# A change to a kernel

A Trainium2 kernel in raw Bass. Each change is traced through the code before it is run; then its result is given, and at the end why.

## The inputs

From the reference program:

~~~python
kernel_name = 'mk_perceiver_d2_seqx_r4_1e10bf'
~~~

The reference program's inputs, by name, type and shape:

~~~text
x: float32 [8, 64, 256]
ctx_1024: float32 [8, 1601, 256]
L0_xattn_Wq: float32 [256, 256]
L0_xattn_Wk: float32 [256, 256]
L0_xattn_Wv: float32 [256, 256]
L0_xattn_Wo: float32 [256, 256]
L0_attn_Wq: float32 [256, 256]
L0_attn_Wk: float32 [256, 256]
L0_attn_Wv: float32 [256, 256]
L0_attn_Wo: float32 [256, 256]
L0_attn_bo: float32 [256]
L0_ffn_Wg: float32 [256, 256]
L0_ffn_bg: float32 [256]
L0_ffn_We: float32 [8, 256, 256]
L0_ffn_be: float32 [8, 256]
L1_xattn_Wq: float32 [256, 256]
L1_xattn_bq: float32 [256]
L1_xattn_Wk: float32 [256, 256]
L1_xattn_bk: float32 [256]
L1_xattn_Wv: float32 [256, 256]
L1_xattn_bv: float32 [256]
L1_xattn_Wo: float32 [256, 256]
L1_xattn_bo: float32 [256]
L1_attn_A: float32 [64, 64]
L1_attn_B: float32 [64, 256]
L1_attn_C: float32 [256, 64]
L1_attn_gamma: float32 [256]
L1_attn_beta: float32 [256]
L1_ffn_router_gate: float32 [8, 256]
L1_ffn_w_gate: float32 [8, 1024, 256]
L1_ffn_router_up: float32 [8, 256]
L1_ffn_w_up: float32 [8, 1024, 256]
L1_ffn_router_down: float32 [8, 1024]
L1_ffn_w_down: float32 [8, 256, 1024]
~~~

## The kernel

This version passes the check below. Parts that the changes do not touch are left out, as marked.

~~~python
from contextlib import ExitStack
import concourse.bass as bass
import numpy as np
from concourse import mybir
F32 = mybir.dt.float32
F16 = mybir.dt.float16
U32 = mybir.dt.uint32
ALU = mybir.AluOpType
ACT = mybir.ActivationFunctionType
AX = mybir.AxisListType
P = 128
D = 256
KC = D // P
B = 8
NQ = 64
T = B * NQ
TT = T // P
H = 16
DH = D // H
NP = H // 2
S = 1601
KT = -(-S // P)
HALF = (S + 1) // 2
E = 8
FI = 1024
IT = FI // P
N = 64
BANK = 512
STACK = 96
VW = DH + 1
GROUPS = H // 4
W_SCALE = 256.0
M_SCALE = 64.0
LN_EPS = 1e-5
F32_MAX = 3.4028234663852886e38
CLAMP = 1e6
HALVES = [(0, HALF), (HALF, S - HALF)]
TILE_ROWS = [min(P, S - P * k) for k in range(KT)]
QUARTERS = [(0, HALF - HALF // 2), (HALF - HALF // 2, HALF // 2), (HALF, HALF // 2), (HALF + HALF // 2, HALF // 2)]
QW = QUARTERS[0][1]
V_TILES = [range(2 * v, min(2 * v + 2, KT)) for v in range((KT + 1) // 2)]
K_UNITS, V_UNITS = 8, len(V_TILES)
PROLOGUE_UNITS = ("K0 K1 K2 K3 Q K4 K5 K6 P0 P1 K7 P2 P3 V0 P4 P5 V1 P6 P7 P8 P9 P10 P11 P12 P13 P14 P15 T "
                  "N0 N1 N2 N3").split()
STEP_UNITS = {0: ["V2", "P0", "S", "W"],
# ... lines 46 to 55 left out
              11: ["S", "P13", "N1", "P14", "W"],
              12: ["S", "P15", "N2", "W", "T", "N3"]}
OWN_UNITS = ("V2", "V3", "V4", "V5", "V6")
CTX_STEPS = {4: 0, 6: 1, 8: 2, 10: 3}
LAG = 3
PRING = 5
READ_BY = {"K": ("khi_done", K_UNITS), "N": ("khi_done", K_UNITS), "V": ("v_done", V_UNITS),
           "P": ("max_done", 2 * NP), "T": ("row_done", 1), "O": ("oT_done", 1)}
def place(name, kind):
    if name[0] in "KNV":
        return int(name[1:]) % 2
    return 3 if kind == "prologue" and name[0] == "P" and int(name[1:]) % 2 else 2
def pair_and_half(i):
    return (i // 2, i % 2) if i < NP else (NP // 2 + i % (NP // 2), (i - NP) // (NP // 2))
def exp_buffer(u, k):
    step = KT * u + k
    return step % 4 if step < 16 else (step - 16) % PRING
def steps_back(buffer, u, k):
    at = KT * u + k
    for back in range(1, 2 * KT):
        s = (at - back) % (2 * KT)
        if buffer(s // KT, s % KT) == buffer(u, k):
            return back
    raise AssertionError
def has_unit(kind, name):
    if name in ("S", "W") or name in OWN_UNITS:
        return True
    if name == "O":
        return kind != "first"
    if name[0] == "N":
        return kind in ("first", "inner")
    return kind != "last"
def batches_ahead(kind, name):
    if kind in ("prologue", "end"):
        return 1 if name[0] == "N" else 0
    return 0 if name in OWN_UNITS else {"O": -1, "N": 2}.get(name[0], 1)
def build(nc, d, out):
    with ExitStack() as ctx:
        def sb(stack, name, shape, dt=F32):
            return stack.enter_context(nc.sbuf_tensor(name, shape, dt))
        sems = {}
        def sem(name):
            if name not in sems:
                sems[name] = ctx.enter_context(nc.semaphore(name))
            return sems[name]
        def need(eng, name, value):
            if isinstance(value, int) and value <= 0:
                return
            eng.wait_ge(sem(name), value)
        x = sb(ctx, "x", [P, TT, D])
        oT = sb(ctx, "oT", [P, GROUPS, T])
        wkv32 = sb(ctx, "wkv32", [P, KC, 2, D])
        wkh = [sb(ctx, f"wkh{i}", [P, KC, D], F16) for i in range(2)]
        wkl = [sb(ctx, f"wkl{i}", [P, KC, D], F16) for i in range(2)]
        wvh = [sb(ctx, f"wvh{i}", [P, KC, D], F16) for i in range(2)]
        wvl = [sb(ctx, f"wvl{i}", [P, KC, D], F16) for i in range(2)]
# ... lines 112 to 115 left out
        small = sb(ctx, "small", [P, 24])
        bias = sb(ctx, "bias", [P, 2, 2])
        rows = sb(ctx, "rows", [P, 6, D])
        sel = sb(ctx, "sel", [P, P])
        am = sb(ctx, "am", [N, 6, 2, N])
        half = sb(ctx, "half", [P, TT])
        SM_EVEN, SM_IOTA, SM_MIX = 0, 2, 10
        lnb = {}
        def ln_buffers(stack, tag):
            lnb[tag] = dict(
                xn=sb(stack, f"xn_{tag}", [P, TT, D]), xnT=sb(stack, f"xnT_{tag}", [P, KC, T]),
                h=sb(stack, f"xh_{tag}", [P, KC, T], F16), l=sb(stack, f"xl_{tag}", [P, KC, T], F16),
                st=sb(stack, f"st_{tag}", [P, TT, 6]), mv=sb(stack, f"mv_{tag}", [P, TT, 2]),
                ve=sb(stack, f"ve_{tag}", [P, TT]), rstd=sb(stack, f"rs_{tag}", [P, TT]))
# ... lines 130 to 200 left out
        qs = sb(ctx, "qs", [STACK, NP, B, P], F16)
        qbh = sb(ctx, "qbh", [P, 2, B, 2, NQ], F16)
        qbcur = sb(ctx, "qbcur", [P, 2, P], F16)
        qcur = [sb(ctx, f"qcur{i}", [STACK + 1, NP, P], F16) for i in range(2)]
        ks = [sb(ctx, f"ks{i}", [P, NP, S], F16) for i in range(2)]
        qbl = ks[1][:, 0:2, 0:2 * T].rearrange("p m (b h q) -> p m b h q", b=B, h=2)
        k32 = sb(ctx, "k32", [P, 4, QW])
        kh = sb(ctx, "kh", [P, 2, S], F16)
        kl = sb(ctx, "kl", [P, 2, S], F16)
        v = sb(ctx, "v", [P, KT, H, VW])
        mpart = sb(ctx, "mpart", [P, NP, 2])
        m32 = sb(ctx, "m32", [P, NP])
        m16 = sb(ctx, "m16", [P, NP], F16)
        rinv = sb(ctx, "rinv", [P, GROUPS, NQ])
        osum = sb(ctx, "osum", [P, GROUPS, NQ])
        ps = ctx.enter_context(nc.psum_tensor("ps", [P, 8, BANK], F32))
# ... lines 217 to 219 left out
        block = ctx.enter_context(nc.Block())
        def kind_of(b):
            return {0: "first", B - 2: "next_to_last", B - 1: "last"}.get(b, "inner") if isinstance(b, int) else "inner"
        def units(kind):
            if kind == "prologue":
                return [n for n in PROLOGUE_UNITS if n != "Q"]
            if kind == "end":
                return ["O"]
            return [n for k in range(KT) for n in STEP_UNITS[k] if n not in ("S", "W") and has_unit(kind, n)]
        def last_use(kind, g, name):
            def signal(kind_, g_, n):
                sem_name, per = READ_BY[n[0]]
                return sem_name, per * (g_ + batches_ahead(kind_, n)) + int(n[1:] or 0) + 1
            def shared(names, kind_):
                return [n for n in names if place(n, kind_) == place(name, kind)]
# ... lines 235 to 243 left out
        def heads_by_dim(q):
            return q.rearrange("p (a c) -> p c a", a=H).unsqueeze(3).broadcast_to([P, DH, H, 4])
        def each_batch(eng, layer, body):
            body(0, 0)
            with eng.Fori(0, (B - 4) // 2) as i:
                body(2 * i + 1, 1)
                body(2 * i + 2, 0)
            for b in range(B - 3, B):
                body(b, b % 2)
        @block.sync
        def _(sp):
            def load(dst, src, name):
                sp.dma_start(dst, src).then_inc(sem(name), 16)
            def load_ctx(g, b):
                for h, (k0, w) in enumerate(HALVES):
                    need(sp, "clo_done", 4 * g + 2 * h - 2)
                    load(c32[:, h, :, 0:w], d["ctxT"][b, :, :, k0:k0 + w], f"ctx_in{h}")
            def restack(g, u, mts=(0, 1)):
                for mt in mts:
                    sp.wait_ge(sem("klo_done"), K_UNITS * g + 4 * mt + 4)
                    if mt == mts[0]:
                        need(sp, "main_mm", 2 * KT * (g - 1) + 1)
                    for j in range(4):
                        r, pair = slice(32 * j, 32 * j + 32), 4 * mt + j
                        load(ks[u][0:32, pair, :], kh[r, mt, :], f"stacked{mt}")
                        load(ks[u][32:64, pair, :], kl[r, mt, :], f"stacked{mt}")
                        load(ks[u][64:96, pair, :], kh[r, mt, :], f"stacked{mt}")
            def store_parts(g, u):
                sp.wait_ge(sem("clo_done"), 4 * g + 4)
                for part, c in enumerate((ch, cl)):
                    load(d["cparts"][g, part], c[u][:, :, :], f"parts_stored{u}")
            def load_parts(g, b, u):
                for h in range(2):
                    need(sp, f"parts_in{h}", 32 * (g - B))
                for h, (k0, w) in enumerate(HALVES):
                    sp.wait_ge(sem("v_mm"), V_UNITS * (g - 2) + (4 if h == 0 else V_UNITS))
                    for part, c in enumerate((ch, cl)):
                        load(c[u][:, :, k0:k0 + w], d["cparts"][b, part, :, :, k0:k0 + w], f"parts_in{h}")
            load(x[:, :, :], d["x"], "x_in")
            for layer in range(2):
# ... lines 284 to 302 left out
                if layer == 0:
                    store_parts(0, 0)
                    load_ctx(2, 2)
                    store_parts(1, 1)
                def body(b, u):
                    g = g0 + b
                    ahead = isinstance(b, int) and b >= B - 3
                    lastb = isinstance(b, int) and b == B - 1
                    if not lastb:
                        restack(g + 1, 1 - u, (0,))
                    if layer == 1 and kind_of(b) in ("first", "inner"):
                        load_parts(g + 2, b + 2, u)
                    elif layer == 0 and kind_of(b) in ("next_to_last", "last"):
                        for u_ in range(2):
                            sp.wait_ge(sem(f"parts_stored{u_}"), 32 * ((b + 2 - u_) // 2))
                        load_parts(g + 2, b + 2 - B, u)
                    if not lastb:
                        restack(g + 1, 1 - u, (1,))
                    if layer == 0 and not ahead:
                        load_ctx(g + 3, b + 3)
                    if layer == 0 and kind_of(b) in ("first", "inner"):
                        store_parts(g + 2, u)
# ... lines 325 to 351 left out
        def _(pool):
            def load(dst, src, name):
                pool.dma_start(dst, src).then_inc(sem(name), 16)
            powers = [0]
            def inverse_root(tag):
                powers[0] += 1
                pool.wait_ge(sem("var_ready"), powers[0])
                nc.gpsimd.tensor_tensor(lnb[tag]["rstd"][:, :], lnb[tag]["ve"][:, :], half[:, :], ALU.pow)\
                  .then_inc(sem("rstd_ready"), 1)
            nc.gpsimd.memset(half[:, :], -0.5).then_inc(sem("half_ready"), 1)
            load(small[:, :], d["small"], "const_in")
            load(bias[:, :, :], d["bias"], "const_in")
            load(rows[:, :, :], d["rows"], "const_in")
            load(sel[:, :], d["sel"], "const_in")
            load(am[:, 0, :, :], d["am"], "am_in")
            load(wq[:, :, :], d["wq"][0], "wq_in")
            load(wo[:, :, :], d["wo"][0], "wo_in")
            def cross(layer):
                g0 = B * layer
                nc.gpsimd.memset(v[:, :, :, DH:VW], 1.0).then_inc(sem("v_ones"), 1)
                def klo(g, units):
                    for ku in units:
                        mt, (k0, w) = ku // 4, QUARTERS[ku % 4]
                        pool.wait_ge(sem("khi_done"), K_UNITS * g + ku + 1)
                        need(pool, "klo_done", K_UNITS * g + ku)
                        nc.gpsimd.tensor_tensor(kl[:, mt, k0:k0 + w], k32[:, ku % 4, 0:w], kh[:, mt, k0:k0 + w],
                                                ALU.subtract).then_inc(sem("klo_done"), 1)
                klo(g0, range(8))
                klo(g0 + 1, range(4))
                def body(b, u):
                    g = g0 + b
                    for k in range(KT):
                        for name in STEP_UNITS[k]:
                            if name[0] in "KN" and has_unit(kind_of(b), name):
                                klo(g + batches_ahead("inner", name), [int(name[1])])
                each_batch(pool, layer, body)
            pool.wait_ge(sem("half_ready"), 1)
            inverse_root("mid")
            cross(0)
            pool.wait_ge(sem("x_cross"), 1)
            pool.wait_ge(sem("mid_free"), 1)
            load(aw[:, :, :, :], d["aw"], "aw_in")
            load(fw32[:, :, :], d["fw"], "fw_in")
            load(fb32[:, :], d["fb"], "fw_in")
            load(wg[:, :, :], d["wg"], "wg_in")
            nc.gpsimd.memset(ones16[:, :], 1.0).then_inc(sem("ones16"), 1)
            load(wq[:, :, :], d["wq"][1], "wq_in")
            load(wo[:, :, :], d["wo"][1], "wo_in")
            load(wkv32[:, :, :, :], d["wkv"][1], "wkv1_in")
            for _ in range(3):
                inverse_root("mid")
            pool.wait_ge(sem("mid_done"), 3)
            cross(1)
            pool.wait_ge(sem("x_cross"), 2)
            load(bT[:, :, :], d["bT"], "ssm_in")
            load(cT[:, :], d["cT"], "ssm_in")
# ... lines 408 to 410 left out
            for it in range(IT):
                pool.wait_ge(sem("ihi_done"), it + 1)
                nc.gpsimd.tensor_tensor(il[:, it, :], i32[:, it % 2, :], ih[:, it, :],
                                        ALU.subtract).then_inc(sem("ilo_done"), 1)
        @block.tensor
        def _(pe):
            def mm(o, lhsT, rhs, start, stop, shared=False):
                return nc.tensor.matmul(o, lhsT, rhs, start=start, stop=stop, skip_group_check=shared)
            def use_slot(kind, g, name):
                before = last_use(kind, g, name)
                if before:
                    need(pe, *before)
                return slot[place(name, kind)]
            def input_ready(layer, g, h):
                if layer == 0:
                    pe.wait_ge(sem("clo_done"), 4 * g + 2 * h + 2)
                else:
                    for h_ in range(h + 1):
                        pe.wait_ge(sem(f"parts_in{h_}"), 32 * (g - B + 1))
            def k_unit(layer, g, u, ku, o):
                mt, (k0, w) = ku // 4, QUARTERS[ku % 4]
                input_ready(layer, g, ku % 4 // 2)
                for kc in range(KC):
                    for n, (a, c) in enumerate(((wkh, ch), (wkh, cl), (wkl, ch))):
                        last = mm(o[:, 0:w], a[layer][:, kc, mt * P:mt * P + P], c[u][:, kc, k0:k0 + w],
                                  kc == 0 and n == 0, kc == KC - 1 and n == 2)
                last.then_inc(sem("k_mm"), 1)
            def v_unit(layer, g, u, vu, o):
                input_ready(layer, g, int(P * (V_TILES[vu][-1] + 1) > HALF))
                for i, kt in enumerate(V_TILES[vu]):
                    n = TILE_ROWS[kt]
                    for kc in range(KC):
                        for m, (c, w) in enumerate(((ch, wvh), (ch, wvl), (cl, wvh))):
                            last = mm(o[0:n, D * i:D * i + D], c[u][:, kc, P * kt:P * kt + n], w[layer][:, kc, :],
                                      kc == 0 and m == 0, kc == KC - 1 and m == 2)
                last.then_inc(sem("v_mm"), 1)
            def p_unit(g, i, o):
                j, h = pair_and_half(i)
                k0, w = HALVES[h]
                r, mt = slice(32 * (j % 4), 32 * (j % 4) + 32), j // 4
                if i == 0:
                    pe.wait_ge(sem("qbcur_ready"), g + 1)
                pe.wait_ge(sem("khi_done"), K_UNITS * g + 4 * mt + 2 * h + 2)
                for a0, a1 in ((0, BANK), (BANK, w)):
                    last = mm(o[:, a0:a1], qbcur[r, mt, :], kh[r, mt, k0 + a0:k0 + a1], True, True)
                last.then_inc(sem("p_mm"), 1)
            def t_unit(g, o):
                pe.wait_ge(sem("m_ready"), g + 1)
                for j in range(NP):
                    last = mm(o[0:1, P * j:P * j + P], m16[:, j:j + 1], ident16[:, :], True, True)
                last.then_inc(sem("t_mm"), 1)
            def o_unit(g, o):
                pe.wait_ge(sem("o_copied"), g + 1)
                mm(o[:, 0:GROUPS * NQ], sel[:, :], osum[:, :, :].rearrange("p g q -> p (g q)"), True,
                   True).then_inc(sem("o_mm"), 1)
# ... lines 466 to 480 left out
            def scores(g, u, k):
                n = TILE_ROWS[k]
                if k == 0:
                    pe.wait_ge(sem("qcur_ready"), g + 1)
                    pe.wait_ge(sem("row_done"), g + 1)
                    for mt in range(2):
                        pe.wait_ge(sem(f"stacked{mt}"), 16 * 12 * (g + 1))
                for hb in range(2):
                    need(pe, "exp_done", 2 * KT * g + 2 * k - 1 + hb)
# ... lines 490 to 499 left out
                    pe.wait_ge(sem("v_done"), V_UNITS * g + k // 2 + 1)
                pe.wait_ge(sem("exp_done"), 2 * KT * g + 2 * k + 2)
# ... lines 502 to 507 left out
            def cross(layer):
                g0 = B * layer
                pe.wait_ge(sem("kvw_ready"), layer + 1)
                for name in PROLOGUE_UNITS:
                    if name == "Q":
                        transposes(3 * layer, "mid", 6)
                        pe.wait_ge(sem("wq_in"), 16 * (layer + 1))
                        q_projection(layer)
                        continue
                    run_unit(layer, "prologue", g0, 0, name)
                pe.wait_ge(sem("ones_in"), 32 * (layer + 1))
                pe.wait_ge(sem("pv_clear"), layer + 1)
                def body(b, u):
                    g, kind = g0 + b, kind_of(b)
                    for k in range(KT):
                        for name in STEP_UNITS[k]:
                            if not has_unit(kind, name):
                                continue
                            if name == "S":
                                scores(g, u, k)
                            elif name == "W" and k >= LAG:
                                weigh(g, u, k - LAG)
                            elif name == "W":
                                if kind != "first":
                                    weigh(g - 1, 1 - u, KT + k - LAG)
                            else:
                                run_unit(layer, kind, g, u, name)
                    if kind == "last":
                        for k in range(KT - LAG, KT):
                            weigh(g, u, k)
                        run_unit(layer, "end", g, u, "O")
                each_batch(pe, layer, body)
            def transposes(m, tag, bank=4):
                for t in range(TT):
                    pe.wait_ge(sem("xn_ready"), TT * m + t + 1)
                    for kc in range(KC):
                        last = nc.tensor.transpose(ps[:, bank + kc, P * t:P * t + P], lnb[tag]["xn"][:, t, P * kc:P * kc + P],
                                                   ident[:, :])
                last.then_inc(sem("xnT_mm"), 1)
                pe.wait_ge(sem("xnT_ready"), m + 1)
            def q_projection(layer):
                for mt in range(2):
                    for kc in range(KC):
                        last = mm(ps[:, mt, :], wq[:, kc, P * mt:P * mt + P], lnb["mid"]["xnT"][:, kc, :],
                                  kc == 0, kc == KC - 1)
                last.then_inc(sem("q_mm"), 1)
            def out_projection(layer):
                pe.wait_ge(sem("oT_done"), B * (layer + 1))
                pe.wait_ge(sem("wo_in"), 16 * (layer + 1))
                for t in range(TT):
                    for e in range(GROUPS):
                        last = mm(ps[:, t // 2, D * (t % 2):D * (t % 2) + D], oT[:, e, P * t:P * t + P], wo[:, e, :],
                                  e == 0, e == GROUPS - 1)
                last.then_inc(sem("xo_mm"), 1)
# ... lines 562 to 666 left out
            def scaled_transposes(i):
                pe.wait_ge(sem(f"xc_ready{i % 2}"), i // 2 + 1)
                if i >= 2:
                    pe.wait_ge(sem("xcl_ready"), i - 1)
                for t in range(TT):
                    for kc in range(KC):
                        last = nc.tensor.transpose(ps[:, 4 + 2 * (i % 2) + kc, P * t:P * t + P],
                                                   xc[:, i % 2, t, P * kc:P * kc + P], ident[:, :])
                last.then_inc(sem("xcT_mm"), 1)
            def router_down(it):
                pe.wait_ge(sem("inter"), it + 1)
                last = mm(ps[0:E, 4, :], rdw[:, it, :], i32[:, it % 2, :], it == 0, it == IT - 1)
                last.then_inc(sem("rd_mm"), 1)
# ... lines 680 to 722 left out
        def _(act):
            def copy_T(m, tag, parts=False, bank=4):
                act.wait_ge(sem("xnT_mm"), m + 1)
                nc.scalar.activation(lnb[tag]["xnT"][:, :, :], ps[:, bank:bank + 2, :], ACT.Copy)\
                   .then_inc(sem("xnT_ready"), 1)
                if parts:
                    act.wait_ge(sem("xnT_ready"), m + 1)
                    nc.scalar.activation(lnb[tag]["h"][:, :, :], lnb[tag]["xnT"][:, :, :], ACT.Copy)\
                       .then_inc(sem("xh_ready"), 1)
            def split_kv(layer):
                act.wait_ge(sem(f"wkv{layer}_in"), 16)
                nc.scalar.activation(wkh[layer][:, :, :], wkv32[:, :, 0, :], ACT.Copy, scale=W_SCALE)
                nc.scalar.activation(wvh[layer][:, :, :], wkv32[:, :, 1, :], ACT.Copy, scale=W_SCALE)\
                   .then_inc(sem("kvh_ready"), 1)
            def split_ctx(g, u, i):
                h, kc = i // 2, i % 2
                k0, w = HALVES[h]
                act.wait_ge(sem(f"ctx_in{h}"), 16 * (g + 1))
                need(act, "v_mm", V_UNITS * (g - 2) + (4 if h == 0 else V_UNITS))
                need(act, f"parts_stored{u}", 16 * g - 16 * u)
                nc.scalar.activation(ch[u][:, kc, k0:k0 + w], c32[:, h, kc, 0:w], ACT.Copy).then_inc(sem("chi_done"), 1)
            def after_unit(layer, kind, g, b, u, name):
                letter, i = name[0], int(name[1:] or 0)
                o = slot[place(name, kind)]
                ahead = batches_ahead(kind, name)
                gu = g + ahead
                if letter in "KN":
                    mt, (k0, w) = i // 4, QUARTERS[i % 4]
                    act.wait_ge(sem("k_mm"), K_UNITS * gu + i + 1)
                    need(act, "klo_done", K_UNITS * gu + i - 3)
                    need(act, f"stacked{mt}", 16 * 12 * gu)
                    how = dict(scale=1 / W_SCALE)
                    func = ACT.Copy
                    if layer:
                        func, how["bias"] = ACT.Identity, bias[:, 1, mt:mt + 1]
                    nc.scalar.activation(k32[:, i % 4, 0:w], o[:, 0:w], func, **how).then_inc(sem("k32_done"), 1)
                    nc.scalar.activation(kh[:, mt, k0:k0 + w], o[:, 0:w], func, **how).then_inc(sem("khi_done"), 1)
                elif letter == "V" and layer == 0:
                    kts = V_TILES[i]
                    n = TILE_ROWS[kts[0]]
                    act.wait_ge(sem("v_mm"), V_UNITS * gu + i + 1)
                    need(act, "pv_mm", KT * (gu - 1) + kts[-1] + 1)
                    nc.scalar.activation(v[0:n, kts[0]:kts[-1] + 1, :, 0:DH],
                                         o[0:n, 0:D * len(kts)].rearrange("p (k h d) -> p k h d", h=H, d=DH),
                                         ACT.Copy, scale=1 / W_SCALE).then_inc(sem("v_done"), 1)
                elif letter == "T":
                    uu = (u, 1 - u)[ahead]
                    act.wait_ge(sem("t_mm"), gu + 1)
                    need(act, "main_mm", 2 * KT * (gu - 1))
                    nc.scalar.activation(qcur[uu][STACK:STACK + 1, :, :],
                                         o[0:1, :].rearrange("p (j q) -> p j q", j=NP), ACT.Copy, scale=-1.0)\
                       .then_inc(sem("row_done"), 1)
            def exps(g, u, k):
                n = TILE_ROWS[k]
                need(act, "pv_mm", KT * g + k - steps_back(exp_buffer, u, k) + 1)
                for hb in range(2):
                    act.wait_ge(sem("main_mm"), 2 * KT * g + 2 * k + hb + 1)
                    nc.scalar.activation(p32[0:n, exp_buffer(u, k), BANK * hb:BANK * hb + BANK], ps[0:n, hb, :],
                                         ACT.Exp, scale=DH ** -0.5).then_inc(sem("exp_done"), 1)
            def cross(layer):
                g0 = B * layer
                if layer == 0:
                    for i in range(4):
                        split_ctx(0, 0, i)
                for name in PROLOGUE_UNITS:
                    if name == "Q":
                        copy_T(3 * layer, "mid", bank=6)
                        if layer == 0:
                            for i in range(4):
                                split_ctx(1, 1, i)
                        act.wait_ge(sem("q_mm"), layer + 1)
                        for mt in range(2):
                            if layer:
                                ins = nc.scalar.activation(q32[:, mt, :], ps[:, mt, :], ACT.Identity,
                                                           bias=bias[:, 0, mt:mt + 1])
                            else:
                                ins = nc.scalar.activation(q32[:, mt, :], ps[:, mt, :], ACT.Copy)
                            ins.then_inc(sem("q32_done"), 1)
                        continue
                    after_unit(layer, "prologue", g0, 0, 0, name)
                def body(b, u):
                    g, kind = g0 + b, kind_of(b)
                    for k in range(KT):
                        for name in STEP_UNITS[k]:
                            if name == "S":
                                exps(g, u, k)
                            elif name != "W" and has_unit(kind, name):
                                after_unit(layer, kind, g, b, u, name)
                        if k in CTX_STEPS and layer == 0 and kind in ("first", "inner"):
                            split_ctx(g + 2, u, CTX_STEPS[k])
                    if kind == "last":
                        after_unit(layer, "end", g, b, u, "O")
                each_batch(act, layer, body)
# ... lines 816 to 820 left out
            for t in range(2):
                act.wait_ge(sem("a_qk_mm"), t + 1)
                nc.scalar.activation(a_q[:, t, :, :, :], heads_by_dim(ps[:, t, 0:D]), ACT.Copy)
                nc.scalar.activation(a_k[:, t, :], ps[:, t, D:2 * D], ACT.Copy).then_inc(sem("a_qk"), 1)
            act.wait_ge(sem("fw_in"), 32)
            nc.scalar.activation(fwh[:, :, :], fw32[:, :, :], ACT.Copy, scale=W_SCALE)
            nc.scalar.activation(fbh[:, :], fb32[:, :], ACT.Copy, scale=W_SCALE).then_inc(sem("fwh_ready"), 1)
            act.wait_ge(sem("a_max"), 1)
            for t in range(TT):
# ... lines 830 to 832 left out
            act.wait_ge(sem("a_wT_mm"), 1)
            nc.scalar.activation(a_wT[:, :, :], ps[:, 6:8, :], ACT.Copy).then_inc(sem("a_wT"), 1)
            act.wait_ge(sem("a_m_mm"), 1)
            nc.scalar.activation(a_m[:, :, :], ps[:, 5, :].rearrange("p (t c) -> p t c", t=TT), ACT.Copy)\
# ... lines 837 to 844 left out
            for i in range(TT * E // 2):
                act.wait_ge(sem("f_mm"), i + 1)
                for n in range(2):
# ... lines 848 to 851 left out
                    nc.scalar.activation(f_y[:, q % 4, :], ps[:, 4 + i % 4, D * n:D * n + D], ACT.Relu,
                                         scale=f_w[:, i // 4, e:e + 1]).then_inc(sem("f_r"), 1)
            split_kv(1)
            nc.scalar.nop().then_inc(sem("mid_done"), 1)
            act.wait_ge(sem("mid_done"), 3)
            act.wait_ge(sem("const_in"), 64)
            cross(1)
            copy_T(4, "ssm")
            act.wait_ge(sem("u_mm"), 1)
            nc.scalar.activation(st_s[:, :, :], ps[0:N, 2, :].rearrange("n (b q) -> n b q", b=B), ACT.Copy)\
               .then_inc(sem("scan"), 1)
            for k in range(1, 6):
                act.wait_ge(sem("am_mm"), k)
                nc.scalar.activation(am[:, k, :, :], ps[0:N, 0:2, 0:N], ACT.Copy).then_inc(sem("am_pow"), 1)
            act.wait_ge(sem("y_mm"), 1)
            nc.scalar.activation(g_a[:, :, :], ps[:, 6:8, :].rearrange("p b (t c) -> p (b t) c", t=2), ACT.Gelu)\
# ... lines 868 to 873 left out
            def split_w(w):
                act.wait_ge(sem(f"w_in{w % 3}"), 16 * (w // 3 + 1))
                if w == 2 * IT or w == 2 * IT + 1:
                    act.wait_ge(sem("gu_mm"), w - 1)
                elif w > 2 * IT:
                    act.wait_ge(sem("d_mm"), w - 2 * IT - 1)
                elif w >= 2:
                    act.wait_ge(sem("gu_mm"), w - 1)
                nc.scalar.activation(wh[:, w % 2, :], w32[:, w % 3, :], ACT.Copy, scale=W_SCALE)\
                   .then_inc(sem("whi_done"), 1)
            def exp_gap(n):
                act.wait_ge(sem("r_top"), n + 1)
                lo, hi = (0, 2 * TT) if n == 0 else (2 * TT, 3 * TT)
                nc.scalar.activation(pr[:, lo:hi, 1:2], prt[:, lo:hi, 1:2], ACT.Exp).then_inc(sem("r_exp"), 1)
            def inner(it):
                act.wait_ge(sem("gu_mm"), 2 * it + 1)
                need(act, "inter", it)
                nc.scalar.activation(sg[:, 0, :], ps[:, 2 * (it % 2), :], ACT.Exp, scale=-1 / W_SCALE)\
                   .then_inc(sem("sg"), 1)
                act.wait_ge(sem("inter"), it + 1)
                nc.scalar.activation(ih[:, it, :], i32[:, it % 2, :], ACT.Copy).then_inc(sem("ihi_done"), 1)
            split_w(0)
            split_w(1)
            exp_gap(0)
            def scale_tokens(i):
                r, e = i // E, i % E
                for t in range(TT):
                    ins = nc.scalar.activation(xc[:, 1, t, :], lnb["moe"]["xn"][:, t, :], ACT.Copy,
                                               scale=cmb[:, TT * r + t, e:e + 1])
                ins.then_inc(sem("xc_ready1"), 1)
# ... lines 904 to 920 left out
            act.wait_ge(sem("rd_mm"), IT)
            nc.scalar.activation(ldT[:, :], ps[0:E, 4, :], ACT.Copy).then_inc(sem("ldT_ready"), 1)
            split_w(2 * IT + 1)
            exp_gap(1)
# ... lines 925 to 927 left out
        def _(dve):
            chained, powers = [0], [0]
            def link(ins):
                chained[0] += 1
                ins.then_inc(sem("dve_chain"), 1)
                dve.wait_ge(sem("dve_chain"), chained[0])
            def stats(tag, src):
                st, mv = lnb[tag]["st"], lnb[tag]["mv"]
                for t in range(TT):
                    ins = nc.vector.bn_stats(st[:, t, :], src[:, t, :])
                link(ins)
                for t in range(TT):
                    ins = nc.vector.bn_aggr(mv[:, t, :], st[:, t, :])
                link(ins)
                nc.vector.tensor_scalar(lnb[tag]["ve"][:, :].unsqueeze(2), mv[:, :, 1:2], LN_EPS, None, ALU.add)\
                  .then_inc(sem("var_ready"), 1)
                powers[0] += 1
                dve.wait_ge(sem("rstd_ready"), powers[0])
            def layernorm(tag, src, dst):
                stats(tag, src)
                mv, rstd = lnb[tag]["mv"], lnb[tag]["rstd"]
                for t in range(TT):
                    yield nc.vector.tensor_scalar(dst[:, t, :], src[:, t, :], mv[:, t, 0:1], rstd[:, t:t + 1],
                                                  ALU.subtract, ALU.mult)
            def norm_x(tag):
                for ins in layernorm(tag, x, lnb[tag]["xn"]):
                    ins.then_inc(sem("xn_ready"), 1)
            def split_kv(layer):
                dve.wait_ge(sem("kvh_ready"), layer + 1)
                for n, (hi, lo) in enumerate(((wkh, wkl), (wvh, wvl))):
                    ins = nc.vector.scalar_tensor_tensor(lo[layer][:, :, :], wkv32[:, :, n, :], W_SCALE,
                                                         hi[layer][:, :, :], ALU.mult, ALU.subtract)
                ins.then_inc(sem("kvw_ready"), 1)
            def split_ctx(g, u, i):
                h, kc = i // 2, i % 2
                k0, w = HALVES[h]
                dve.wait_ge(sem("chi_done"), 4 * g + i + 1)
                nc.vector.tensor_tensor(cl[u][:, kc, k0:k0 + w], c32[:, h, kc, 0:w], ch[u][:, kc, k0:k0 + w],
                                        ALU.subtract).then_inc(sem("clo_done"), 1)
            def after_unit(layer, kind, g, b, name):
                letter, i = name[0], int(name[1:] or 0)
                o = slot[place(name, kind)]
                ahead = batches_ahead(kind, name)
                gu = g + ahead
                if letter == "V":
                    kts = V_TILES[i]
                    n = TILE_ROWS[kts[0]]
                    dve.wait_ge(sem("v_mm"), V_UNITS * gu + i + 1)
                    need(dve, "pv_mm", KT * (gu - 1) + kts[-1] + 1)
                    nc.vector.scalar_tensor_tensor(
                        v[0:n, kts[0]:kts[-1] + 1, :, 0:DH],
                        o[0:n, 0:D * len(kts)].rearrange("p (k h d) -> p k h d", h=H, d=DH), 1 / W_SCALE,
                        rows[0:n, 5, :].rearrange("p (h d) -> p h d", h=H).unsqueeze(1)
                        .broadcast_to([n, len(kts), H, DH]), ALU.mult, ALU.add).then_inc(sem("v_done"), 1)
                elif letter == "O":
                    bo = b + ahead
                    dve.wait_ge(sem("o_mm"), gu + 1)
                    nc.vector.reciprocal(rinv[:, :, :], o[:, 0:GROUPS * NQ].rearrange("p (g q) -> p g q", g=GROUPS))\
                      .then_inc(sem("o_inverse"), 1)
                    dve.wait_ge(sem("o_inverse"), gu + 1)
                    nc.vector.tensor_tensor(oT[:, :, bass.ds(NQ * bo, NQ)], osum[:, :, :], rinv[:, :, :], ALU.mult)\
                      .then_inc(sem("oT_done"), 1)
                elif letter == "P":
                    j, h = pair_and_half(i)
                    w = HALVES[h][1]
                    dve.wait_ge(sem("p_mm"), 2 * NP * gu + i + 1)
                    if i == 0:
                        need(dve, "m32_done", gu)
                    nc.vector.reduce_max(mpart[:, j, h:h + 1], o[:, 0:w], AX.X).then_inc(sem("max_done"), 1)
                elif letter == "T":
                    max_ready(gu)
            def max_ready(g):
                dve.wait_ge(sem("max_done"), 2 * NP * (g + 1))
                need(dve, "m_ready", g)
                nc.vector.tensor_tensor(m32[:, :].unsqueeze(2), mpart[:, :, 0:1], mpart[:, :, 1:2], ALU.max)\
                   .then_inc(sem("m32_done"), 1)
                dve.wait_ge(sem("m32_done"), g + 1)
                need(dve, "t_mm", g)
                nc.vector.tensor_scalar(m16[:, :], m32[:, :], 1 / M_SCALE, None, ALU.mult).then_inc(sem("m_ready"), 1)
            def take_high_queries(g, b):
                need(dve, "p_mm", 2 * NP * g)
                nc.vector.tensor_copy(qbcur[:, :, :].rearrange("p m (h q) -> p m h q", h=2), qbh[:, :, b, :, :])\
                  .then_inc(sem("qbcur_ready"), 1)
            def take_queries(g, b, u):
                need(dve, "main_mm", 2 * KT * (g - 1))
                nc.vector.tensor_copy(qcur[u][0:STACK, :, :], qs[:, :, b, :]).then_inc(sem("qcur_ready"), 1)
            def take_sums(g):
                dve.wait_ge(sem("pv_mm"), KT * (g + 1))
                need(dve, "oT_done", g)
                nc.vector.tensor_copy(osum[:, :, :], pvb).then_inc(sem("o_copied"), 1)
            def cross(layer):
                g0 = B * layer
                if layer == 0:
                    for i in range(4):
                        split_ctx(0, 0, i)
                dve.wait_ge(sem("v_ones"), layer + 1)
                for name in PROLOGUE_UNITS:
                    if name == "Q":
                        dve.wait_ge(sem("q32_done"), 2 * (layer + 1))
                        link(nc.vector.tensor_copy(qh[:, :, :], q32[:, :, :]))
                        link(nc.vector.tensor_tensor(ql[:, :, :], q32[:, :, :], qh[:, :, :], ALU.subtract))
                        for dst, src in ((qbh, qh), (qbl, ql)):
                            for side in range(2):
                                ins = nc.vector.tensor_scalar(dst[:, :, :, side, :],
                                                              src[:, :, :].rearrange("p m (b q) -> p m b q", b=B),
                                                              small[:, SM_EVEN + side:SM_EVEN + side + 1], None, ALU.mult)
                        ins.then_inc(sem("qb_ready"), 1)
                        dve.wait_ge(sem("qb_ready"), layer + 1)
                        take_high_queries(g0, 0)
                        continue
                    if name == "T":
                        dve.wait_ge(sem("qs_in"), 16 * 6 * (layer + 1))
                        take_queries(g0, 0, 0)
                    if name[0] in ("PT", "VPT")[layer]:
                        after_unit(layer, "prologue", g0, 0, name)
                    if name == "K3" and layer == 0:
                        for i in range(4):
                            split_ctx(1, 1, i)
                dve.wait_ge(sem("max_done"), 2 * NP * (g0 + 1))
                nc.vector.memset(pvb, 0.0).then_inc(sem("pv_clear"), 1)
                def body(b, u):
                    g, kind = g0 + b, kind_of(b)
                    for k in range(KT):
                        if k == 0 and kind != "last":
                            take_high_queries(g + 1, b + 1)
                        for name in STEP_UNITS[k]:
                            if name == "S":
                                if k == LAG and kind != "first":
                                    take_sums(g - 1)
                                if k == 1 and kind != "last":
                                    take_queries(g + 1, b + 1, 1 - u)
                            elif name[0] in ("PTO", "VPTO")[layer] and has_unit(kind, name):
                                after_unit(layer, kind, g, b, name)
                        if k in CTX_STEPS and layer == 0 and kind in ("first", "inner"):
                            split_ctx(g + 2, u, CTX_STEPS[k])
                    if kind == "last":
                        take_sums(g)
                        after_unit(layer, "end", g, b, "O")
                each_batch(dve, layer, body)
                dve.wait_ge(sem("xo_mm"), layer + 1)
                o = ps[:, 0:2, :].rearrange("p b (t c) -> p (b t) c", t=2)
                link(nc.vector.tensor_tensor(x[:, :, :], x[:, :, :], o, ALU.add))
                if layer:
                    link(nc.vector.tensor_tensor(x[:, :, :], x[:, :, :],
                                                 rows[:, 2:3, :].broadcast_to([P, TT, D]), ALU.add))
                nc.vector.nop().then_inc(sem("x_cross"), 1)
            dve.wait_ge(sem("x_in"), 16)
            norm_x("mid")
            dve.wait_ge(sem("ident_in"), 16)
            nc.vector.tensor_copy(ident16[:, :], ident[:, :]).then_inc(sem("const_ready"), 1)
            split_kv(0)
            dve.wait_ge(sem("const_in"), 64)
            cross(0)
            nc.vector.nop().then_inc(sem("mid_free"), 1)
            norm_x("mid")
            dve.wait_ge(sem("a_v_mm"), 1)
            nc.vector.tensor_copy(a_v[:, :, :], ps[:, 6:8, :].rearrange("p b (t c) -> p (b t) c", t=2))\
              .then_inc(sem("a_v"), 1)
            for t in range(2, TT):
# ... lines 1087 to 1090 left out
            nc.vector.scalar_tensor_tensor(fwl[:, :, :], fw32[:, :, :], W_SCALE, fwh[:, :, :], ALU.mult,
                                           ALU.subtract).then_inc(sem("fw_ready"), 1)
            nc.vector.scalar_tensor_tensor(fbl[:, :], fb32[:, :], W_SCALE, fbh[:, :], ALU.mult,
                                           ALU.subtract).then_inc(sem("fw_ready"), 1)
            dve.wait_ge(sem("a_e_mm"), 1)
            link(nc.vector.reduce_max(a_s[:, 0, :], ps[:, 4, 0:H * TT].rearrange("p (t c) -> p t c", t=TT), AX.X))
# ... lines 1097 to 1125 left out
            link(nc.vector.reduce_max(f_s[:, 2, :], lg[:, :, :], AX.X))
            nc.vector.tensor_scalar(f_s[:, 0, :], f_s[:, 2, :], -1.0, None, ALU.mult).then_inc(sem("f_m"), 1)
            dve.wait_ge(sem("f_e"), 1)
            link(nc.vector.reciprocal(f_s[:, 2, :], f_s[:, 1, :]))
# ... lines 1130 to 1143 left out
            for q in range(TT * E):
                t = q // E
                dve.wait_ge(sem("f_r"), q + 1)
                need(dve, "f_add", q)
                nc.vector.tensor_tensor(x[:, t, :], x[:, t, :], f_y[:, q % 4, :], ALU.add).then_inc(sem("f_add"), 1)
            dve.wait_ge(sem("f_add"), TT * E)
            split_kv(1)
            nc.vector.nop().then_inc(sem("mid_done"), 1)
            norm_x("mid")
            dve.wait_ge(sem("xn_ready"), 4 * TT)
            nc.vector.nop().then_inc(sem("mid_done"), 1)
            cross(1)
            norm_x("ssm")
            for k in range(6):
                back = 1 << k
                dve.wait_ge(sem("scan_mm"), k + 1)
                nc.vector.tensor_tensor(st_s[:, :, back:NQ], st_s[:, :, back:NQ],
                                        ps[0:N, 3, 0:B * (NQ - back)].rearrange("n (b q) -> n b q", b=B),
                                        ALU.add).then_inc(sem("scan"), 1)
            link(nc.vector.memset(g_z[:, :, :], 0.0))
            dve.wait_ge(sem("gelu"), 1)
# ... lines 1165 to 1182 left out
            def split_w(w):
                dve.wait_ge(sem("whi_done"), w + 1)
                nc.vector.scalar_tensor_tensor(wl[:, w % 2, :], w32[:, w % 3, :], W_SCALE, wh[:, w % 2, :],
                                               ALU.mult, ALU.subtract).then_inc(sem("wlo_done"), 1)
            def top2(lo, hi, n):
                for i in range(lo, hi):
                    ins = nc.vector.max(top[:, i, :], lgm[:, i, :])
# ... lines 1190 to 1213 left out
            def scale_tokens(i):
                r, e = i // E, i % E
                if i >= 2:
                    dve.wait_ge(sem("xcT_mm"), i - 1)
                for t in range(TT):
                    ins = nc.vector.tensor_scalar(xc[:, i % 2, t, :], xn[:, t, :], cmb[:, TT * r + t, e:e + 1], None,
                                                  ALU.mult)
                ins.then_inc(sem("xc_ready0"), 1)
            nc.vector.nop().then_inc(sem("cmb_ready"), 1)
            scale_tokens(0)
            for i in range(2 * E):
                dve.wait_ge(sem("xch_ready"), i + 1)
                b_ = 4 + 2 * (i % 2)
                nc.vector.tensor_tensor(xcl[i // E][:, i % E, :, :], ps[:, b_:b_ + 2, :], xch[i // E][:, i % E, :, :],
                                        ALU.subtract).then_inc(sem("xcl_ready"), 1)
                if i % 2 == 0 and i + 2 < 2 * E:
                    scale_tokens(i + 2)
                if i in (E // 2, E):
                    split_w(i // (E // 2))
            for it in range(IT):
# ... lines 1234 to 1244 left out
                nc.vector.scalar_tensor_tensor(i32[:, it % 2, :], u_ps, 1 / (W_SCALE * W_SCALE), sg[:, 1, :],
                                               ALU.mult, ALU.mult).then_inc(sem("inter"), 1)
                if it < IT - 1:
                    split_w(2 * it + 4)
# ... lines 1249 to 1268 left out
    def chunks(w):
        return w.reshape(-1, P, w.shape[1]).transpose(1, 0, 2)
# ... lines 1271 to 1293 left out
    gu = np.stack([a["L1_ffn_w_gate"], a["L1_ffn_w_up"]])
# ... lines 1295 to 1307 left out
def kernel(**inputs):
# ... lines 1309 to 1312 left out
    d = {k: nc.dram_tensor(f"in_{k}", w.shape, mybir.dt.from_np(w.dtype), kind="ExternalInput").ap()
         for k, w in arrays.items()}
    d["scratch"] = nc.dram_tensor("scratch", (B, H, NQ, DH), F32, kind="Internal").ap()
    d["cparts"] = nc.dram_tensor("cparts", (B, 2, P, KC, S), mybir.dt.float16, kind="Internal").ap()
    d["qscratch"] = nc.dram_tensor("qscratch", (2, P, 2, 2 * T), mybir.dt.float16, kind="Internal").ap()
    out = nc.dram_tensor("out", (T, D), F32, kind="ExternalOutput").ap()
# ... lines 1319 to 1322 left out
~~~

## The check

Each version is built for the chip and then run in the instruction-level simulator with its race detector on. The run must end, and the outputs must be finite and agree with the reference within bounds. A version can fail by a data race, a semaphore race, a deadlock, NaN or inf, wrong values, a read of memory that it has not written, or a refusal by the build. The simulator fills memory that was never written with NaN and refuses most reads of bytes that still belong to an earlier tile.

## Change 1, to the kernel above

~~~diff
--- before.py
+++ after.py
@@ -30,6 +30,7 @@
 VW = DH + 1
 GROUPS = H // 4
 W_SCALE = 256.0
+K_SCALE = 16.0
 M_SCALE = 64.0
 LN_EPS = 1e-5
 F32_MAX = 3.4028234663852886e38
@@ -59,7 +60,7 @@
 CTX_STEPS = {4: 0, 6: 1, 8: 2, 10: 3}
 LAG = 3
 PRING = 5
-READ_BY = {"K": ("khi_done", K_UNITS), "N": ("khi_done", K_UNITS), "V": ("v_done", V_UNITS),
+READ_BY = {"K": ("klo_done", K_UNITS), "N": ("klo_done", K_UNITS), "V": ("v_done", V_UNITS),
            "P": ("max_done", 2 * NP), "T": ("row_done", 1), "O": ("oT_done", 1)}
 def place(name, kind):
     if name[0] in "KNV":
@@ -204,7 +205,7 @@
         qcur = [sb(ctx, f"qcur{i}", [STACK + 1, NP, P], F16) for i in range(2)]
         ks = [sb(ctx, f"ks{i}", [P, NP, S], F16) for i in range(2)]
         qbl = ks[1][:, 0:2, 0:2 * T].rearrange("p m (b h q) -> p m b h q", b=B, h=2)
-        k32 = sb(ctx, "k32", [P, 4, QW])
+        bk16 = sb(ctx, "bk16", [P, 2])
         kh = sb(ctx, "kh", [P, 2, S], F16)
         kl = sb(ctx, "kl", [P, 2, S], F16)
         v = sb(ctx, "v", [P, KT, H, VW])
@@ -369,22 +370,6 @@
             def cross(layer):
                 g0 = B * layer
                 nc.gpsimd.memset(v[:, :, :, DH:VW], 1.0).then_inc(sem("v_ones"), 1)
-                def klo(g, units):
-                    for ku in units:
-                        mt, (k0, w) = ku // 4, QUARTERS[ku % 4]
-                        pool.wait_ge(sem("khi_done"), K_UNITS * g + ku + 1)
-                        need(pool, "klo_done", K_UNITS * g + ku)
-                        nc.gpsimd.tensor_tensor(kl[:, mt, k0:k0 + w], k32[:, ku % 4, 0:w], kh[:, mt, k0:k0 + w],
-                                                ALU.subtract).then_inc(sem("klo_done"), 1)
-                klo(g0, range(8))
-                klo(g0 + 1, range(4))
-                def body(b, u):
-                    g = g0 + b
-                    for k in range(KT):
-                        for name in STEP_UNITS[k]:
-                            if name[0] in "KN" and has_unit(kind_of(b), name):
-                                klo(g + batches_ahead("inner", name), [int(name[1])])
-                each_batch(pool, layer, body)
             pool.wait_ge(sem("half_ready"), 1)
             inverse_root("mid")
             cross(0)
@@ -731,7 +716,7 @@
                        .then_inc(sem("xh_ready"), 1)
             def split_kv(layer):
                 act.wait_ge(sem(f"wkv{layer}_in"), 16)
-                nc.scalar.activation(wkh[layer][:, :, :], wkv32[:, :, 0, :], ACT.Copy, scale=W_SCALE)
+                nc.scalar.activation(wkh[layer][:, :, :], wkv32[:, :, 0, :], ACT.Copy, scale=K_SCALE)
                 nc.scalar.activation(wvh[layer][:, :, :], wkv32[:, :, 1, :], ACT.Copy, scale=W_SCALE)\
                    .then_inc(sem("kvh_ready"), 1)
             def split_ctx(g, u, i):
@@ -749,14 +734,13 @@
                 if letter in "KN":
                     mt, (k0, w) = i // 4, QUARTERS[i % 4]
                     act.wait_ge(sem("k_mm"), K_UNITS * gu + i + 1)
-                    need(act, "klo_done", K_UNITS * gu + i - 3)
                     need(act, f"stacked{mt}", 16 * 12 * gu)
-                    how = dict(scale=1 / W_SCALE)
-                    func = ACT.Copy
                     if layer:
-                        func, how["bias"] = ACT.Identity, bias[:, 1, mt:mt + 1]
-                    nc.scalar.activation(k32[:, i % 4, 0:w], o[:, 0:w], func, **how).then_inc(sem("k32_done"), 1)
-                    nc.scalar.activation(kh[:, mt, k0:k0 + w], o[:, 0:w], func, **how).then_inc(sem("khi_done"), 1)
+                        ins = nc.scalar.activation(kh[:, mt, k0:k0 + w], o[:, 0:w], ACT.Identity,
+                                                   bias=bk16[:, mt:mt + 1])
+                    else:
+                        ins = nc.scalar.activation(kh[:, mt, k0:k0 + w], o[:, 0:w], ACT.Copy)
+                    ins.then_inc(sem("khi_done"), 1)
                 elif letter == "V" and layer == 0:
                     kts = V_TILES[i]
                     n = TILE_ROWS[kts[0]]
@@ -778,7 +762,7 @@
                 for hb in range(2):
                     act.wait_ge(sem("main_mm"), 2 * KT * g + 2 * k + hb + 1)
                     nc.scalar.activation(p32[0:n, exp_buffer(u, k), BANK * hb:BANK * hb + BANK], ps[0:n, hb, :],
-                                         ACT.Exp, scale=DH ** -0.5).then_inc(sem("exp_done"), 1)
+                                         ACT.Exp, scale=DH ** -0.5 / K_SCALE).then_inc(sem("exp_done"), 1)
             def cross(layer):
                 g0 = B * layer
                 if layer == 0:
@@ -855,6 +839,7 @@
             nc.scalar.nop().then_inc(sem("mid_done"), 1)
             act.wait_ge(sem("mid_done"), 3)
             act.wait_ge(sem("const_in"), 64)
+            act.wait_ge(sem("bk_ready"), 1)
             cross(1)
             copy_T(4, "ssm")
             act.wait_ge(sem("u_mm"), 1)
@@ -954,8 +939,8 @@
                     ins.then_inc(sem("xn_ready"), 1)
             def split_kv(layer):
                 dve.wait_ge(sem("kvh_ready"), layer + 1)
-                for n, (hi, lo) in enumerate(((wkh, wkl), (wvh, wvl))):
-                    ins = nc.vector.scalar_tensor_tensor(lo[layer][:, :, :], wkv32[:, :, n, :], W_SCALE,
+                for n, (hi, lo, scale) in enumerate(((wkh, wkl, K_SCALE), (wvh, wvl, W_SCALE))):
+                    ins = nc.vector.scalar_tensor_tensor(lo[layer][:, :, :], wkv32[:, :, n, :], scale,
                                                          hi[layer][:, :, :], ALU.mult, ALU.subtract)
                 ins.then_inc(sem("kvw_ready"), 1)
             def split_ctx(g, u, i):
@@ -969,7 +954,14 @@
                 o = slot[place(name, kind)]
                 ahead = batches_ahead(kind, name)
                 gu = g + ahead
-                if letter == "V":
+                if letter in "KN":
+                    mt, (k0, w) = i // 4, QUARTERS[i % 4]
+                    dve.wait_ge(sem("khi_done"), K_UNITS * gu + i + 1)
+                    need(dve, f"stacked{mt}", 16 * 12 * gu)
+                    nc.vector.scalar_tensor_tensor(kl[:, mt, k0:k0 + w], o[:, 0:w],
+                                                   bk16[:, mt:mt + 1] if layer else 0.0, kh[:, mt, k0:k0 + w],
+                                                   ALU.add, ALU.subtract).then_inc(sem("klo_done"), 1)
+                elif letter == "V":
                     kts = V_TILES[i]
                     n = TILE_ROWS[kts[0]]
                     dve.wait_ge(sem("v_mm"), V_UNITS * gu + i + 1)
@@ -1038,7 +1030,7 @@
                     if name == "T":
                         dve.wait_ge(sem("qs_in"), 16 * 6 * (layer + 1))
                         take_queries(g0, 0, 0)
-                    if name[0] in ("PT", "VPT")[layer]:
+                    if name[0] in ("KNPT", "KNVPT")[layer]:
                         after_unit(layer, "prologue", g0, 0, name)
                     if name == "K3" and layer == 0:
                         for i in range(4):
@@ -1056,7 +1048,7 @@
                                     take_sums(g - 1)
                                 if k == 1 and kind != "last":
                                     take_queries(g + 1, b + 1, 1 - u)
-                            elif name[0] in ("PTO", "VPTO")[layer] and has_unit(kind, name):
+                            elif name[0] in ("KNPTO", "KNVPTO")[layer] and has_unit(kind, name):
                                 after_unit(layer, kind, g, b, name)
                         if k in CTX_STEPS and layer == 0 and kind in ("first", "inner"):
                             split_ctx(g + 2, u, CTX_STEPS[k])
@@ -1077,6 +1069,7 @@
             nc.vector.tensor_copy(ident16[:, :], ident[:, :]).then_inc(sem("const_ready"), 1)
             split_kv(0)
             dve.wait_ge(sem("const_in"), 64)
+            nc.vector.tensor_scalar(bk16[:, :], bias[:, 1, :], K_SCALE, None, ALU.mult).then_inc(sem("bk_ready"), 1)
             cross(0)
             nc.vector.nop().then_inc(sem("mid_free"), 1)
             norm_x("mid")
@@ -1152,6 +1145,7 @@
             norm_x("mid")
             dve.wait_ge(sem("xn_ready"), 4 * TT)
             nc.vector.nop().then_inc(sem("mid_done"), 1)
+            dve.wait_ge(sem("bk_ready"), 1)
             cross(1)
             norm_x("ssm")
             for k in range(6):
~~~

### Trace

1. Hunks in order.
 - `K_SCALE = 16.0` is added.
 - `READ_BY` for K and N moves from `khi_done` to `klo_done`; this sets when PE reuses slots 0 and 1.
 - SBUF `k32` (4·401 fp32 per partition) goes; `bk16` [P, 2] fp32 arrives.
 - Pool loses `klo` and its batch loop.
 - ACT `split_kv` scales `wkh` by 16.
 - ACT K/N units lose the `klo_done` wait, the `k32` write and the 1/256 scale; the bias becomes `bk16`.
 - The exp scale is divided by 16.
 - ACT waits `bk_ready` before `cross(1)`.
 - DVE `split_kv` scales `wkl` by 16.
 - DVE gains a K/N unit that reads PSUM, `bk16` and `kh` and writes `kl`.
 - The prologue and body letter filters gain "KN".
 - DVE writes `bk16` before `cross(0)` and waits `bk_ready` before `cross(1)`.

2. Do the scales agree? `wkh` and `wkl` both carry 16·w, so `k_unit` sums 16·k in `o`. Layer 0 stores `kh` = fp16(o). Layer 1 adds `bk16` = 16·`bias[:, 1, :]`. Then `kl` = (o + bk16) − kh, from `ALU.add, ALU.subtract`, which is the fp16 remainder of 16·k. P units use `kh`, so `m32` is also 16 times larger, and `m16` = m32/64 follows. The T row is −m16; the constant row it multiplies is not printed, but it is independent of K and linear, so the subtracted maximum scales by 16 with the scores. `ACT.Exp, scale=DH ** -0.5 / K_SCALE` removes the factor. V keeps `W_SCALE` in both halves of its split and in `1 / W_SCALE`. The algebra agrees.

3. Does fp16 range suffer? Overflow of `kh` would need |k| near 4094. The remainder parts grow by 16 and so sit farther from subnormals than before. The weight low parts shrink by 16, to an absolute step near 2^-24 against the scaled weights, which is near fp32 accuracy. An error of `m16` shifts a whole row of exponents and cancels against the sum column.

4. Is the new DVE instruction legal? It has inputs `o[:, 0:w]` in PSUM, `kh[:, mt, ...]` in SBUF, and a [P, 1] fp32 pointer scalar or 0.0. Only one tensor input is from PSUM, within the limit the Trainium skill sets for VectorE. Width is at most 401, inside one bank of 512. The output is fp16 in SBUF, so the PSUM write rule does not apply. All operands start at partition 0. ACT's Copy and Identity have the same shapes as before.

5. Can ACT and DVE collide in the bank? ACT reads `o` and increments `khi_done` on completion; DVE does `dve.wait_ge(sem("khi_done"), K_UNITS * gu + i + 1)` before reading. PE's next write to that slot waits for the last reader through `READ_BY`, now `klo_done`. For K2 after K0 in slot 0, `signal` gives klo_done ≥ 8·0+0+1 = 1, which is K0's subtraction. That implies khi as well. The body of `last_use` is partly left out; its printed `signal` uses the same formula for either semaphore.

6. What did the dropped ACT wait `need(act, "klo_done", K_UNITS * gu + i - 3)` protect? It protected the four `k32` buffers, now gone. The overwrite of `kh` against the earlier batch's subtraction is a separate question. ACT keeps `need(act, f"stacked{mt}", 16 * 12 * gu)`. For gu = 1, mt 0 that is 192, all 12 DMAs of batch 0, and `restack` began after klo_done ≥ 4. So every batch-0 subtraction of that mt is finished. The same holds at gu = 9 in layer 1 with 192·9. P reads of `kh` precede the K/N matmul in PE program order, and ACT waits on `k_mm`.

7. Is `kl` overwritten while DMAs read it? DVE has `need(dve, f"stacked{mt}", 16 * 12 * gu)` itself. Can that count be met by a later batch? Batch gu's DMAs need klo_done ≥ 8·gu+4·mt+4, which this very unit helps raise, so only earlier batches contribute. Their full total is required, as the skill's multiple-of-16 rule asks.

8. Is `klo_done` still counted in order? The prologue runs K0..K7 (gu 0, values 1 to 8) then N0..N3 (gu 1, values 9 to 12). In the body, remaining K units use g+1 and N units g+2, as Pool's loop counted. A single DVE queue is strict FIFO, so its ordered increments replace Pool's explicit self-wait.

9. Can the prologue deadlock? DVE, layer 0: K0–K3 each wait on ACT, which only needs PE. PE's K2 and K3 wait for DVE's K0 and K1. After K3 DVE enters `split_ctx(1, 1, i)`, needing `chi_done` 5..8, produced by ACT after `copy_T`. PE reaches the Q transposes after K3, and needs nothing later from DVE. DVE then does Q, and K4 on PE needs klo_done 3, already given. P0 needs `qbcur_ready`, given in Q. T needs maxima already reduced, and on DVE it precedes N0. N0 on ACT waits stacked0 ≥ 192, which SP supplies after klo_done ≥ 4. `pv_clear` comes after N3 on DVE, and PE waits for it only after its own N3.

10. Does the body deadlock, now that subtractions sit behind other DVE work? Step 3 `take_sums(g-1)` waits pv_mm ≥ 13·g, whose last `weigh` is PE's step 2. `take_high_queries` waits on P15 of the preceding trip. Step 12 runs P15, N2, T, N3 on DVE; ACT runs N2, T, N3; PE runs P15, N2, W, T, N3. T's `t_mm` needs DVE's `m_ready`, before N3 on DVE. Each dependency points backward in unit order.

 Layer 1 V0 on DVE waits pv_mm 13·g+2, from PE step 4. A following K on PE may depend on DVE work behind V0. In layer 0 the same V wait sits in ACT's queue ahead of ACT's K units, and PE then depended on `khi_done` behind it in the same unit order; the P units already sat behind V on DVE in layer 1. Middle unit lists are left out, so the exact steps stay unseen.

11. SP in a middle trip: `restack(g+1, mt 0)` uses N0..N3 of the preceding trip; mt 1 uses K4..K7 of this one. `load_ctx(g+3)` follows and is consumed next trip. K4 on DVE needs stacked1 ≥ 192·(g+1), supplied by the preceding trip. In the last batches `has_unit` drops K for "last" and N for "next_to_last" on all engines alike, so no wait lacks its increment.

12. What did Pool's removed block order? Its waits were `khi_done` and `klo_done`. Pool now reaches `pool.wait_ge(sem("x_cross"), 1)` early and stops there; `wkv32`, `aw` and the others load only afterwards. The layer 1 memset of `v` follows x_cross 1 and mid_done 3. After `cross(1)`, `x_cross` 2 still guards `bT` and `cT`.

13. Is `bk16` written before use? DVE writes it after `const_in` ≥ 64. Layer 1 readers follow `act.wait_ge(sem("bk_ready"), 1)` and the DVE wait of the same kind. Layer 0 does not read it. SBUF shrinks by about 6.4 KB per partition. The printed code has no remaining read of `k32` or `k32_done`.

14. Weighing: no fault emerges. The riskiest new access is DVE's late read of the K slot in PSUM, closed by `READ_BY` naming `klo_done`. The remaining doubt is in the left-out middle unit lists and `last_use`. The forecast is that the version should pass.

Verdict before the run: it passes the check (chance of passing: 88 in 100).

### Result

The version read memory that it had not written, or went out of bounds.

~~~text
RuntimeError: Attempt to read data for sbuf tensor bk16 (id: 126) accessed memory that's potentially conflicting with
  - fwl (line 96, 
~~~

## Trying a fix

The message says that an access through `bk16` touched bytes in conflict with `fwl`; it is cut after `fwl (line 96, `, so the rest of its list is unknown. `bk16` took the place of `k32` among the buffers of `cross`. These likely reuse the space of the phase between the two `cross` calls, by a stack in left-out lines. DVE writes `bk16` before `cross(0)`, and then writes `fwl` between the calls. The K units of `cross(1)` read `bk16` with no new write, and `bk_ready` still stands at 1. The added `tensor_scalar` before `cross(0)` sets this off; step 13 checked only order. A repair can give `bk16` its values after the last use of `fwl`. Writing it just before `cross(1)` does so and needs no longer-lived space, unlike allocating it beside `bias`. No other added buffer spans the phase.

~~~diff
--- before.py
+++ after.py
@@ -1070,5 +1070,4 @@
             split_kv(0)
             dve.wait_ge(sem("const_in"), 64)
-            nc.vector.tensor_scalar(bk16[:, :], bias[:, 1, :], K_SCALE, None, ALU.mult).then_inc(sem("bk_ready"), 1)
             cross(0)
             nc.vector.nop().then_inc(sem("mid_free"), 1)
@@ -1146,4 +1145,5 @@
             dve.wait_ge(sem("xn_ready"), 4 * TT)
             nc.vector.nop().then_inc(sem("mid_done"), 1)
+            nc.vector.tensor_scalar(bk16[:, :], bias[:, 1, :], K_SCALE, None, ALU.mult).then_inc(sem("bk_ready"), 1)
             dve.wait_ge(sem("bk_ready"), 1)
             cross(1)
~~~

DVE has waited for all `f_r` and `f_add` counts by then, so the expert matmuls that likely read `fwl` are finished. `bk_ready` still reaches 1 once, before ACT and DVE read `bk16`, and layer 0 never reads it. Space is unchanged. The new risk is an unseen tensor under the same bytes with a later reader, or a fault in layer 1 that the stop hid. Neither looks likely, so the version should pass. Chance of passing: 87 in 100.

The patched version passed the check.

The run confirms that `bk16` written after the middle phase serves layer 1; it was not run on a chip. The patch cures the fault and gives up only the early computation of `bk16`. That the bytes are shared through a stack, and that the expert matmuls read `fwl`, are guesses at left-out lines. "`step 13 checked only order`" is false: that step also reckoned the SBUF total. The allocation of `bk16` beside `bias`, which the try weighs, would be another place to mend.

## Why change 1 failed

A value in SBUF lasts only while no other buffer is written over the same bytes. That such bytes may not be read under the old name comes from the check and the message. A semaphore counts the first write and says nothing about later ones. By the code's order a chip would likely add the other buffer's bits to K as a bias (not run). The kernel before the change read `bias[:, 1, mt:mt + 1]`, allocated in the early group.

The trace in hindsight. Step 13 went wrong. It asked whether `bk16` is "written before use" and closed on `act.wait_ge(sem("bk_ready"), 1)`. That the bytes last through the middle phase was assumed.

The printed code gives signs that they do not. `cross` repeats `nc.gpsimd.memset(v[:, :, :, DH:VW], 1.0)` for each layer, and PE waits `ones_in` at `32 * (layer + 1)`, so constants in this group are set up again for layer 1. Pool loads `aw` and `fw32` only after `x_cross` and `mid_free`, as a phase that takes over space would. `bk16` stood three lines above `v`, yet was written once and first read in layer 1, while `bias` stands in the early group. The new allocation was listed in step 1 and then checked only for size.

Step 14 therefore named the wrong riskiest access: the late PSUM read stands in the patched version too. The size arithmetic of step 13 (4·401·4 = 6416 bytes for `k32`) and the `klo_done` counts hold on recount.

To carry over. When a change adds a value computed once before a phase and read in a later one, check that its allocation outlives the phase between, or that the value is written again after it; a semaphore on the write does not show that the bytes survive among scratch buffers that each phase sets up again.
